# A change to a kernel

A Trainium2 kernel in Tile. Each change is traced through the code before it is run; then its result is given, and at the end why.

## The inputs

The reference program's inputs, by name, type and shape:

~~~text
x: float32 [4, 32, 128, 128]
L0_conv_norm1_w: float32 [1]
L0_conv_norm1_b: float32 [1]
L0_conv_Kcw: float32 [1, 32, 32, 17, 2]
L0_conv_Ksw: float32 [32, 1]
L0_conv_Qcw: float32 [1, 32, 32, 17, 2]
L0_conv_Qsw: float32 [32, 1]
L0_conv_Vcw: float32 [1, 32, 32, 17, 2]
L0_conv_Vsw: float32 [32, 1]
L0_conv_Pcw: float32 [32, 1, 64, 33, 2]
L0_conv_Psw: float32 [1, 32]
L0_conv_attn_w: float32 [1]
L0_conv_attn_b: float32 [1]
L0_conv_norm2_w: float32 [1]
L0_conv_norm2_b: float32 [1]
L0_conv_m0cw: float32 [1, 1, 64, 33, 2]
L0_conv_m0sw: float32 [1, 1]
L0_conv_m1cw: float32 [1, 1, 64, 33, 2]
L0_conv_m1sw: float32 [1, 1]
L0_conv_mon_w: float32 [1]
L0_conv_mon_b: float32 [1]
L1_attn_W1: float32 [256, 16]
L1_attn_b1: float32 [16]
L1_attn_w2: float32 [16, 1]
L1_attn_b2: float32 [1]
L1_ffn_router_w: float32 [128, 8]
L1_ffn_router_b: float32 [8]
L1_ffn_expert_w: float32 [8, 128, 128]
L1_ffn_expert_b: float32 [8, 128]
~~~

## The kernel

This version passes the check below. Parts that the changes do not touch are left out, as marked.

~~~python
import numpy as np
import concourse.bass as bass
import concourse.tile as tile
from concourse import mybir
from concourse.masks import make_identity
F32 = mybir.dt.float32
AF = mybir.ActivationFunctionType
ALU = mybir.AluOpType
AX = mybir.AxisListType
PSUM = bass.MemoryType.PSUM
P = 128
B, T, H, C = 4, 32, 128, 128
NH = 32
KX, KY = 64, 33
KA = 17
GI = 8
NPIX = H * C
A = 16
GROUP_SIZES = (6, 5, 5)
DSCALE = 128.0
NE = 8
IC = 1024
NB = IC // P
QC = 512
QB = QC // P
(N1W, N1B, AW, AB, N2W, N2B, MW, MB, S0, S1, B2) = range(11)
B1, W2, RB = 11, 27, 43
NSMALL = 51
def _constants():
    w = np.arange(P)
    kx = np.concatenate([np.arange(32), np.arange(-32, 0)])
    ky = np.arange(KY)
    th = 2 * np.pi / P
    c, s = np.cos(th * np.outer(w, kx)), np.sin(th * np.outer(w, kx))
    rows = np.concatenate([c, -s, -c], 1)
    inv_rows = np.concatenate([c.T, -s.T], 0)
    angle = th * np.outer(w, ky)
    cc, cs = np.cos(angle), np.sin(angle)
    cols1 = np.concatenate([cc[:, 32:33], cs, cc, -cs], 1) / NPIX
    cols2 = np.concatenate([0 * cc[:, :1], -cc, cs, cc], 1) / NPIX
    twice = np.where(ky == 0, 1.0, 2.0)[:, None]
    re, im = twice * cc.T, -twice * cs.T
    inv_cols = np.concatenate([re, im], 0)
    p = np.arange(P)
    same = (p[:, None] % 32 == np.arange(32)[None, :]).astype(np.float64)
# ... lines 46 to 50 left out
    comb[:, :, 2] = -comb[:, :, 0]
    halves = np.concatenate([np.eye(64), np.eye(64)], 0)
    group = (p[:, None] // 4 == p[None, :] // 4) / (4.0 * NPIX / C * T)
    of_group = p[:, None] // 4 == np.arange(32)[None, :]
    by_p = np.concatenate(
        [rows, inv_rows, cols1, cols2, same, block, comb.reshape(P, 96), halves, group, of_group / 4],
        1,
    )
    return by_p.astype(np.float32), inv_cols.astype(np.float32)
NX = 1 + 3 * KY
NCONST = 192 + 128 + 2 * NX + 32 + 4 + 96 + 64 + P + 32
NM = KX * KY
NK = 13
def _signs():
    groups = []
    a = 0
    for m in GROUP_SIZES:
        s = np.zeros((A + 1, 2**m), np.float32)
        for n in range(2**m):
            for i in range(m):
                s[a + i, n] = -1.0 if n >> i & 1 else 1.0
        groups.append(s)
        a += m
    groups[0][A] = 1.0
    return np.concatenate(groups, 1)
def _inv_std(nc, small, out, var, eps, nhalf):
    n = out.shape[1]
    ve = small.tile([P, n], F32, name="ve", tag=f"ve{n}")
    nc.vector.tensor_scalar(ve, var, eps, None, ALU.add)
    nc.gpsimd.tensor_tensor(out, ve, nhalf.to_broadcast([P, n]), ALU.pow)
def layer0(
    tc, x, kcw, qcw, vcw, pcw, m0cw, m1cw, mcol0, heads, small_row, by_p, inv_cols, dram, x1
):
    nc = tc.nc
    pools = [tc.tile_pool(name="l0_const", bufs=1), tc.tile_pool(name="l0_ps", bufs=2, space=PSUM)]
    pools.append(tc.tile_pool(name="l0_x", bufs=2))
    const, ps, images = (p.__enter__() for p in pools)
    def load(b):
        xt = images.tile([P, T, C], F32, name=f"x_{b}", tag="x")
        for g in range(0, T, GI):
            eng = nc.sync if g % 16 == 0 else nc.scalar
            eng.dma_start(out=xt[:, g : g + GI], in_=x[b, g : g + GI].rearrange("t w c -> w t c"))
        return xt
    loaded = load(0)
    cst = const.tile([P, NCONST], F32, name="cst")
    nc.sync.dma_start(out=cst, in_=by_p)
    icol = const.tile([2 * KY, P], F32, name="icol")
    nc.sync.dma_start(out=icol, in_=inv_cols)
    at = [0]
    def columns(n):
        at[0] += n
        return cst[:, at[0] - n : at[0]]
    rows = columns(192)
    inv = columns(128)
    cols1, cols2 = columns(NX), columns(NX)
    same, block = columns(32), columns(4)
    comb, halves, group, of_group = columns(96), columns(64), columns(P), columns(32)
    par = const.tile([P, NSMALL], F32, name="par")
    nc.sync.dma_start(out=par, in_=small_row.partition_broadcast(P))
    ident = const.tile([P, P], F32, name="ident")
    make_identity(nc, ident)
    mean_w = const.tile([P, P], F32, name="mean_w")
    nc.vector.memset(mean_w, 0.5 / P)
    one_of_8 = const.tile([P, 39], F32, name="one_of_8")
    nc.vector.memset(one_of_8, 0.0)
    nc.vector.memset(one_of_8[:, 7:8], 1.0)
    ones = const.tile([P, P], F32, name="ones")
    nc.vector.memset(ones, 1.0)
    mcw, energy, cross = [], [], []
    for n, src in enumerate((m0cw, m1cw)):
        t = const.tile([P, KY, 2], F32, name=f"mcw{n}_raw", tag="mcw_raw")
        m = const.tile([P, 2], F32, name=f"mcol{n}")
        for half in range(2):
            rows_h = slice(half * KX, (half + 1) * KX)
            nc.scalar.dma_start(out=t[rows_h], in_=src)
            nc.scalar.dma_start(out=m[rows_h], in_=mcol0[n])
        w = const.tile([P, 2, KY], F32, name=f"mcw{n}")
        nc.vector.tensor_copy(w, t.rearrange("p y r -> p r y"))
        mcw.append(w)
        sq = const.tile([P, 2, KY], F32, name=f"msq{n}")
        nc.vector.tensor_mul(sq, w, w)
        en = const.tile([P, KY], F32, name=f"energy{n}")
        nc.vector.tensor_tensor(en, sq[:, 0], sq[:, 1], ALU.add)
        lone = const.tile([P, 1], F32, name=f"lone{n}")
        nc.vector.tensor_scalar(lone, en[:, 0:1], 0.5, None, ALU.mult)
        nc.vector.tensor_scalar(en, en, 2.0, None, ALU.mult)
        h = const.tile([P, 2], F32, name=f"hermitian{n}")
# ... lines 138 to 140 left out
        cr = const.tile([P, KY], F32, name=f"cross{n}")
# ... lines 142 to 145 left out
        for r in (0, 64):
            nc.vector.tensor_copy(en[r + 32 : r + 33, 0:1], lone[r + 32 : r + 33])
            for v in (en, cr):
                nc.vector.memset(v[r : r + 1, 0:1], 0.0)
        energy.append(en)
        cross.append(cr)
    w_re = const.tile([P, KA, NH], F32, name="w_re")
    w_im = const.tile([P, KA, NH], F32, name="w_im")
    qk = const.tile([NH, NH], F32, name="qk")
    gb = const.tile([P, 2, 2, NM], F32, name="gb")
    hs = const.tile([NH, 4], F32, name="hs")
    nc.scalar.dma_start(out=hs, in_=heads)
    ks, qs, vs, psw = (hs[:, i : i + 1] for i in range(4))
    pv = const.tile([2 * NH, 1], F32, name="pv")
    nc.scalar.dma_start(out=pv[:NH], in_=heads[:, 2:3])
    nc.scalar.dma_start(out=pv[NH:], in_=heads[:, 2:3])
    psw2 = const.tile([2 * NH, 1], F32, name="psw2")
# ... lines 163 to 165 left out
    work = [
        tc.tile_pool(name="l0_grp", bufs=2),
        tc.tile_pool(name="l0_small", bufs=1),
        tc.tile_pool(name="l0_modes", bufs=1),
# ... lines 170 to 173 left out
    def evacuate(out, in_):
        flip[0] = (flip[0] + 1) % 3
        if flip[0]:
            nc.scalar.copy(out, in_)
        else:
            nc.vector.tensor_copy(out, in_)
    def per_image(name):
        return small.tile([P, T], F32, name=name, tag=name)
    def scalars(op, name, a, b):
        out = per_image(name)
        if isinstance(b, float) or b.shape[1] == 1:
            nc.vector.tensor_scalar(out, a, b, None, op)
        else:
            nc.vector.tensor_tensor(out, a, b, op)
        return out
    def inv_std(name, var, n=T):
        ve, r, t = (one(f"{name}{k}", n) for k in ("_ve", "", "_t"))
        nc.vector.tensor_scalar(ve, var, 1e-5, None, ALU.add)
        nc.scalar.activation(r, ve, AF.Ln)
        nc.scalar.activation(r, r, AF.Exp, scale=-0.5)
        nc.vector.tensor_mul(t, r, r)
        nc.vector.tensor_mul(t, t, ve)
        nc.vector.tensor_scalar(t, t, -0.5, 1.5, ALU.mult, ALU.add)
        nc.vector.tensor_mul(r, r, t)
        return r, ve
    def stats(name, st):
        pk = small.tile([P, 2, T], F32, name="pk", tag="pk")
        sq = small.tile([P, T, 2], F32, name="pk_sq", tag="pk_sq")
# ... lines 202 to 208 left out
        m = ps.tile([P, 2, T], F32, name="m", tag="wide")
# ... lines 210 to 215 left out
    def forward(images, c1, c2, take, change=None):
        n = c1.shape[1]
        z = grp.tile([P, GI, 192], F32, name="z", tag="z")
        for k in range(0, GI, 2):
            pz = ps.tile([P, 2, 192], F32, name="pz", tag="a")
# ... lines 221 to 225 left out
        for k in range(0, GI, 4):
            px = ps.tile([P, 4, n], F32, name="px", tag="b")
# ... lines 228 to 231 left out
    def inverse(spec, take):
        for k in range(0, GI, 4):
            pv2 = ps.tile([2 * KY, 4, P], F32, name="pv2", tag="a")
            for j in range(4):
                nc.tensor.matmul(pv2[:, j], spec[:, k + j], inv, start=True, stop=True)
            v = grp.tile([2 * KY, 4, P], F32, name="v", tag="v", bufs=3)
            evacuate(v, pv2)
            four = ps.tile([P, 4, C], F32, name="four", tag="b")
            for j in range(4):
                nc.tensor.matmul(four[:, j], v[:, j], icol, start=True, stop=True)
            take(k, four)
    def logarithms():
        tc.keep_in_program_order(nc.scalar.preload_act_table_set("natural_log_exp_and_others"))
    logarithms()
    GROUPS = range(0, T, GI)
    def sums(name, matrix, src):
        m = ps.tile(list(src.shape), F32, name=name, tag="wide")
        nc.tensor.matmul(m, matrix, src, start=True, stop=True)
        return m
    def one(name, n=1):
        return small.tile([P, n], F32, name=name, tag=name)
    def image_sums(b, xt):
        rows8 = ps.tile([64, 4, C], F32, name="rows8", tag="wide")
        for g in GROUPS:
            xx2 = grp.tile([P, GI, C], F32, name="xx2", tag="pr", bufs=6)
# ... lines 257 to 267 left out
        ev = grp.tile([64, 4, C], F32, name="ev", tag="v", bufs=3)
        nc.scalar.copy(ev, rows8)
        s12 = ps.tile([P, 2, 512], F32, name="s12", tag="wide")[:, :, :T]
# ... lines 271 to 274 left out
        sv = small.tile([P, 2, T], F32, name="sv", tag="pk_sq")
# ... lines 276 to 284 left out
        gr, _ = inv_std("gn_r", gv, 1)
        gs = one("gs")
        nc.vector.tensor_mul(gs, gm, gr)
        both = small.tile([P, 2, 32], F32, name="both", tag="both")
        nc.vector.tensor_scalar(both[:, 0], of_group, gr, None, ALU.mult)
        nc.vector.tensor_scalar(both[:, 1], of_group, gs, -1.0, ALU.mult, ALU.mult)
        by_group = small.tile([P, 2, 32], F32, name="by_group", tag="by_group")
        nc.vector.tensor_copy(by_group, sums("bg", ones, both))
        n = 1 + 2 * KY
        colg = small.tile([P, 2, n], F32, name="colg", tag="colg")
# ... lines 295 to 306 left out
        y12 = small.tile([P, 2, T], F32, name="y12", tag="pk")
# ... lines 308 to 318 left out
        yr, _ = inv_std("n1_r", yv)
# ... lines 320 to 322 left out
    prep_pool = tc.tile_pool(name="l0_prep", bufs=1)
    prep = prep_pool.__enter__()
    def padded(src, name, tag):
        raw = prep.tile([NH, 32, KA, 2], F32, name=f"{name}_raw", tag="raw", bufs=2)
        nc.sync.dma_start(out=raw, in_=src)
        out = []
        for ri in range(2):
            t = prep.tile([NH, KX, KA], F32, name=f"{name}_{ri}", tag=f"{tag}_{ri}")
# ... lines 331 to 333 left out
            c0 = prep.tile([NH, KX], F32, name=f"{name}_c0_{ri}", tag=f"c0_{ri}")
# ... lines 335 to 346 left out
    t1 = prep.tile([NH, KX, KA], F32, name="t1")
    t2 = prep.tile([NH, KX, KA], F32, name="t2")
    wd = prep.tile([NH, KA, 2, KX], F32, name="wd", tag="wd")
    for part, (a, b, c, d, op) in enumerate(
        (
            (q_re, k_re, q_im, k_im, ALU.add),
            (q_im, k_re, q_re, k_im, ALU.subtract),
        )
    ):
# ... lines 356 to 362 left out
        dst = (w_re, w_im)[part]
        for y0 in range(0, KA, 16):
            n = min(16, KA - y0)
            pt = ps.tile([P, 16, NH], F32, name="pt", tag="a")
# ... lines 367 to 374 left out
    qk1 = prep.tile([NH, 1], F32, name="qk1")
    nc.vector.tensor_scalar(qk1, qs, ks, 128.0, ALU.mult, ALU.mult)
    qkd = prep.tile([NH, NH], F32, name="qkd")
    nc.vector.tensor_scalar(qkd, ident[:NH, :NH], qk1, None, ALU.mult)
    ones_n = prep.tile([NH, NH], F32, name="ones_n")
    nc.vector.memset(ones_n, 1.0)
    pq = ps.tile([NH, NH], F32, name="pq", tag="a")
    nc.tensor.matmul(pq, ones_n, qkd, start=True, stop=True)
    nc.vector.tensor_copy(qk, pq)
    def spectra_of_images(b, xt, normed):
        _, colg, m128, ysc = normed
        n = 1 + 2 * KY
        xx = modes.tile([P, T, n], F32, name=f"xx_{b}", tag="xx")
        for g in GROUPS:
            def scaled(k, px):
                i = slice(g + k, g + k + 4)
                nc.vector.tensor_tensor(
                    xx[:, i], px, ysc[:, i].unsqueeze(2).to_broadcast([P, 4, n]), ALU.mult
                )
            def less_mean(z):
                nc.vector.tensor_scalar(z[:, :, 0], z[:, :, 0], m128, None, ALU.subtract)
                nc.vector.tensor_scalar(z[:, :, P], z[:, :, P], m128, None, ALU.add)
# ... lines 397 to 401 left out
        xd = dram.tile([T, 2, KX, KY], F32, name=f"xd_{b}")
        for part in range(2):
# ... lines 404 to 407 left out
        xm = modes.tile([P, 2 * KA, T], F32, name=f"xm_{b}", tag="xm")
# ... lines 409 to 413 left out
    def value_weights():
        v_re, v_im = padded(vcw, "v", "k")
        pw = prep.tile([NH, KX, KY, 2], F32, name="pw")
        nc.sync.dma_start(out=pw, in_=pcw)
        p1 = prep.tile([NH, KX, KA], F32, name="p1", tag="q_0")
        nc.vector.tensor_scalar(p1, pw[:, :, :KA, 0], psw, None, ALU.add)
        gd = dram.tile([2, NH, NM], F32, name="gd")
        for ri, (b, d, op) in enumerate(
            ((v_re, v_im, ALU.subtract), (v_im, v_re, ALU.add))
        ):
            g = prep.tile([NH, KX, KY], F32, name=f"g{ri}", tag="wd")
# ... lines 425 to 435 left out
    def attention_weights(b, front):
        xx, xm, _ = front
        xs = per_image("xs")
        nc.vector.tensor_copy(xs, xx[:, :, 0])
        xp = ps.tile([P, KA, T], F32, name="xp", tag="wide")
# ... lines 441 to 443 left out
        so = ps.tile([T, T], F32, name="so", tag="wide")
# ... lines 445 to 449 left out
        sod = grp.tile([T, T, T], F32, name="sod", tag="pr", bufs=6)
# ... lines 451 to 456 left out
        sp = ps.tile([P, T, 16], F32, name="sp", tag="b")
        for yy in range(KA):
            xs_p = xp[:, yy].unsqueeze(2).to_broadcast(tt)
            xs_s = xm[:, yy].unsqueeze(2).to_broadcast(tt)
            pa = grp.tile(tt, F32, name="pa", tag="pr", bufs=6)
            pb = grp.tile(tt, F32, name="pb", tag="pr", bufs=6)
# ... lines 463 to 478 left out
        spt = grp.tile([P, T, 16], F32, name="spt", tag="v", bufs=3)
        nc.scalar.copy(spt, sp)
        nn = [2 * NH, T, 16]
        sc = ps.tile(nn, F32, name="sc", tag="wide")
# ... lines 483 to 497 left out
        ph = grp.tile(nn, F32, name="ph", tag="pr", bufs=6)
        mx = small.tile([2 * NH, 16], F32, name="mx", tag="mx")
# ... lines 500 to 502 left out
        sm = small.tile([2 * NH, 16], F32, name="sm", tag="mx")
# ... lines 504 to 506 left out
        prd = dram.tile([2, T, 16, T], F32, name=f"prd_{b}")
        pr = big.tile([P, 4, 2, T], F32, name=f"pr_{b}", tag="prob")
# ... lines 509 to 524 left out
    work = [tc.tile_pool(name="l0_big", bufs=1), tc.tile_pool(name="l0_xb", bufs=4)]
# ... lines 526 to 528 left out
    for b in range(B):
        xt = loaded
        by_group, _, _, ysc = normed
# ... lines 532 to 537 left out
        for h in range(2):
            r = slice(32 * h, 32 * h + 32)
            cm = ps.tile([P, T, 16], F32, name="cm", tag="a")
            nc.tensor.matmul(cm, pv[r].to_broadcast([NH, P]), ph[r], start=True, stop=True)
            cd = grp.tile([P, T, 16], F32, name="cd", tag="v", bufs=3)
# ... lines 543 to 547 left out
        bd = small.tile([P, 4, T], F32, name="bd", tag="bd")
# ... lines 549 to 554 left out
        q = big.tile([P, T, C], F32, name=f"q_{b}", tag="q")
        def skips(c0):
            px = ps.tile([P, 4, P], F32, name="pxt", tag="a")
# ... lines 558 to 566 left out
            xq = grp.tile([P, 4, P], F32, name="xq", tag="v", bufs=3)
# ... lines 568 to 576 left out
            sk = ps.tile([P, 16, T], F32, name="sk", tag="b")
# ... lines 578 to 582 left out
        rs = big.tile([P, KX, KY], F32, name=f"rs_{b}", tag="rs")
        at_c = 0
        for x0 in range(0, KX, NK):
            nk = min(NK, KX - x0)
            m = nk * KY
            po = ps.tile([P, NK * KY], F32, name="po", tag="a")[:, :m]
            for i in range(4):
                xb = late.tile([P, 2, NK * KY], F32, name="xb", tag="xb")[:, :, :m]
# ... lines 591 to 598 left out
                xw = ps.tile([P, 2, 512], F32, name="xw", tag="wide")[:, :, :m]
                for r in range(2):
                    nc.scalar.copy(xw[:, r], xb[:, r])
                for k in range(2):
                    for ri in range(2):
                        u = grp.tile([P, 2, NK * KY], F32, name="u", tag="pr", bufs=6)[:, :, :m]
# ... lines 605 to 622 left out
        yf = big.tile([P, T, 2, KY], F32, name=f"yf_{b}", tag="spec")
        for y0 in range(0, KY, 8):
            n = min(8, KY - y0)
            py = ps.tile([P, 8, 2, T], F32, name="py", tag="b")
# ... lines 627 to 636 left out
        st = grp.tile([P, T, 6], F32, name="st", tag="st")
        for g in GROUPS:
            def add_p(k, four):
                i = slice(g + k, g + k + 4)
                nc.vector.tensor_tensor(q[:, i], q[:, i], four, ALU.add)
                for t in range(g + k, g + k + 4):
                    nc.vector.bn_stats(st[:, t], q[:, t])
            inverse(yf[:, g : g + GI].rearrange("p t r y -> p t (r y)"), add_p)
        qm, qv = stats("q", st)
        qr, _ = inv_std("q_r", qv)
# ... lines 647 to 649 left out
        r2, _ = inv_std("r2", va)
# ... lines 651 to 653 left out
        def add_attention(g):
            for t in range(g, g + GI):
                nc.vector.scalar_tensor_tensor(
                    xr[:, t], q[:, t], ra[:, t : t + 1], xr[:, t], ALU.mult, ALU.add
                )
        def spectra(layer, src):
            w = mcw[layer]
            spec = big.tile([P, T, 2 * KY], F32, name="spec", tag="spec")
            sq = big.tile([P, 2, T, KY], F32, name="sqx", tag=("y", "rs")[layer])
            shape = [P, 4, 2, KY]
            def over_modes(ri):
                return w[:, ri].unsqueeze(1).unsqueeze(1).to_broadcast(shape)
            def halves(t):
                return t.rearrange("p t (r y) -> p t r y", r=2)
            for g in GROUPS:
                def weighted(k, px):
                    i = slice(g + k, g + k + 4)
                    part = grp.tile([P, 4, 2 * KY], F32, name="part", tag="part", bufs=3)
                    nc.scalar.activation(sq[:, 0, i], px[:, :, KY : 2 * KY], AF.Square)
                    nc.vector.tensor_tensor(
                        halves(spec[:, i]), halves(px[:, :, KY:]), over_modes(0), ALU.mult
                    )
                    nc.vector.tensor_tensor(
                        halves(part), halves(px[:, :, : 2 * KY]), over_modes(1), ALU.mult
                    )
                    nc.gpsimd.tensor_tensor(spec[:, i], spec[:, i], part, ALU.add)
# ... lines 680 to 682 left out
        def weighed(name, sq, weights):
            t = sq[:, 1]
            nc.vector.tensor_tensor(
                t, sq[:, 0], weights.unsqueeze(1).to_broadcast([P, T, KY]), ALU.mult
            )
            s = per_image(f"{name}_s")
            nc.vector.tensor_reduce(s, t, AX.X, ALU.add)
            m = ps.tile([P, T], F32, name="ms", tag="wide")
            nc.tensor.matmul(m, ones, s, start=True, stop=True)
            out = per_image(name)
            nc.vector.tensor_copy(out, m)
            return out
# ... lines 695 to 698 left out
        r0, ve = inv_std("r0", v0)
# ... lines 700 to 705 left out
        gl = big.tile([P, T, C], F32, name=f"g_{b}", tag="y")
        st = grp.tile([P, T, 6], F32, name="st", tag="st")
        for g in GROUPS:
            def gelu(k, four):
                for j in range(4):
# ... lines 711 to 714 left out
                    nc.scalar.activation(
# ... lines 716 to 718 left out
                        bias=hb[:, t : t + 1],
                        scale=hs0[:, t : t + 1],
                    )
                    nc.vector.bn_stats(st[:, t], gl[:, t])
# ... lines 723 to 733 left out
        r1, _ = inv_std("r1", v1)
# ... lines 735 to 742 left out
        rm, _ = inv_std("rm", v1)
# ... lines 744 to 753 left out
        for g in GROUPS:
            i = slice(g, g + GI)
            for t in range(g, g + GI):
                nc.scalar.activation(
# ... lines 758 to 760 left out
                    bias=cq[:, t : t + 1],
                    scale=c2[:, t : t + 1],
                )
            nc.gpsimd.tensor_tensor(xr[:, i], xr[:, i], gl[:, i], ALU.add)
            def last(k, four):
                for j in range(4):
                    t = g + k + j
                    nc.vector.scalar_tensor_tensor(
                        xr[:, t], four[:, j], c3[:, t : t + 1], xr[:, t], ALU.mult, ALU.add
                    )
            inverse(spec[:, i], last)
            nc.sync.dma_start(out=x1[b, i].rearrange("t w c -> w t c"), in_=xr[:, i])
    for p in reversed(pools):
        p.__exit__(None, None, None)
def layer1(tc, x1, w1t_in, signs, vec17, expert_w, expert_b, router_w, small_row, out):
    nc = tc.nc
    nblk = T
    pools = [
        tc.tile_pool(name="l1_const", bufs=1),
        tc.tile_pool(name="l1_keys", bufs=2),
        tc.tile_pool(name="l1_work", bufs=2),
        tc.tile_pool(name="l1_small", bufs=2),
        tc.tile_pool(name="l1_ps", bufs=1, space=PSUM),
    ]
    const, keys, work, small, ps = (p.__enter__() for p in pools)
    tc.keep_in_program_order(nc.scalar.preload_act_table_set("natural_log_exp_and_others"))
    ident = const.tile([P, P], F32, name="ident1")
    make_identity(nc, ident)
    par = const.tile([P, NSMALL], F32, name="par1")
    nc.sync.dma_start(out=par, in_=small_row.partition_broadcast(P))
    nhalf = const.tile([P, 1], F32, name="nhalf1")
    nc.vector.memset(nhalf, -0.5)
    wr = const.tile([P, NE], F32, name="wr")
    nc.sync.dma_start(out=wr, in_=router_w)
    we = const.tile([P, NE, C], F32, name="we")
    nc.scalar.dma_start(out=we, in_=expert_w.rearrange("e d c -> d e c"))
    later = const.tile([P, 2, P], F32, name="later")
    nc.gpsimd.memset(later, 1.0)
    nc.gpsimd.affine_select(
        out=later,
        in_=later,
# ... lines 802 to 807 left out
    rank = const.tile([P, NE], F32, name="rank")
    for e in range(NE):
        nc.vector.memset(rank[:, e : e + 1], float(NE - e))
    centre = const.tile([P, P + 1], F32, name="centre")
# ... lines 812 to 814 left out
    def misc(name):
        banks.append(banks.pop(0))
        return ps.tile([P, 512], F32, name=name, tag=banks[-1])
    mean = const.tile([P, P], F32, name="mean")
    nc.vector.memset(mean, 1.0 / C)
    eb = work.tile([P, NE, C], F32, name="eb", tag="xt", bufs=1)
# ... lines 821 to 824 left out
    for w, row in (
        (wr, par[:, RB : RB + NE]),
        (we[:, :4].rearrange("p e c -> p (e c)"), eb[:, :4].rearrange("p e c -> p (e c)")),
        (we[:, 4:].rearrange("p e c -> p (e c)"), eb[:, 4:].rearrange("p e c -> p (e c)")),
    ):
# ... lines 830 to 834 left out
    sg = const.tile([A + 1, P], F32, name="sg")
    nc.sync.dma_start(out=sg, in_=signs)
    w1t = const.tile([A, 2, P], F32, name="w1t")
    nc.sync.dma_start(out=w1t, in_=w1t_in)
    v17 = const.tile([A + 1, 2], F32, name="v17")
    nc.sync.dma_start(out=v17, in_=vec17)
    mq, mk = (const.tile([P, P], F32, name=n) for n in ("mq", "mk"))
    for s, dst in ((0, mq), (1, mk)):
        pm = misc("pm")
        nc.tensor.matmul(pm[:, :P], w1t[:, s], sg[:A], start=True, stop=True)
        nc.vector.tensor_copy(dst, pm[:, :P])
    pv = misc("pv")
    nc.tensor.matmul(pv[:, :2], sg, v17, start=True, stop=True)
    sgv = const.tile([P, 2], F32, name="sgv")
    nc.vector.tensor_copy(sgv, pv[:, :2])
    one = const.tile([P, 1], F32, name="one1")
    nc.vector.memset(one, 1.0)
    pc = misc("pc")
    for k, m in enumerate((mk, mq)):
        nc.tensor.matmul(pc[:, k : k + 1], m, one, start=True, stop=True)
    off = const.tile([P, 2], F32, name="off")
    nc.vector.tensor_scalar(off, pc[:, :2], -1.0, None, ALU.mult)
    nc.vector.tensor_tensor(off[:, 0:1], off[:, 0:1], sgv[:, 0:1], ALU.add)
    kbias, qbias = off[:, 0:1], off[:, 1:2]
    kmul = const.tile([P, 1], F32, name="kmul")
    nc.vector.tensor_scalar(kmul, sgv[:, 1:2], 1.0 / DSCALE, None, ALU.mult)
    NONE, SOME, KEEPS, KEPT, LATER = range(5)
    gap = (LATER, 0.0, 0.0, lambda: None)
    def norm_pieces(src, dst, nb, beside=True):
        st = small.tile([P, NB, 6], F32, name="st", tag="ln_st", bufs=3)
        mv = small.tile([P, NB, 2], F32, name="mv", tag="ln_mv", bufs=3)
        r = small.tile([P, NB], F32, name="r", tag="ln_r", bufs=3)
        mr = small.tile([P, NB], F32, name="mr", tag="ln_mr", bufs=3)
        engine = nc.gpsimd if beside else nc.vector
        def stats(k0):
            for k in range(k0, k0 + 2):
                nc.vector.bn_stats(st[:, k], src[:, k])
        def aggregate(k0):
            for k in range(k0, k0 + 4):
                nc.vector.bn_aggr(mv[:, k], st[:, k])
        def scale():
            v = slice(0, nb)
            engine.tensor_scalar(r[:, v], mv[:, v, 1], 1e-5, None, ALU.add)
            nc.gpsimd.tensor_tensor(r[:, v], r[:, v], nhalf.to_broadcast([P, nb]), ALU.pow)
            engine.tensor_tensor(mr[:, v], mv[:, v, 0], r[:, v], ALU.mult)
            engine.tensor_scalar(mr[:, v], mr[:, v], 1.0, None, ALU.subtract)
        def apply(k0):
            for k in range(k0, k0 + 2):
                engine.tensor_scalar(
                    dst[:, k], src[:, k], r[:, k : k + 1], mr[:, k : k + 1], ALU.mult, ALU.subtract
                )
        sums = [(NONE, 0.6, 0.0, lambda k=k: stats(k)) for k in range(0, nb, 2)]
        after = [(NONE, 0.6, 0.0, lambda k=k: aggregate(k)) for k in range(0, nb, 4)]
        after += [gap, (NONE, 0.0, 2.3, scale), gap]
        for k in range(0, nb, 2):
            after += [(NONE, 0.0, 1.6, lambda k=k: apply(k)), gap]
        return sums, after
    def transpose_half(src, xt, h):
        pt = misc("pt")
        for j in range(4):
            nc.tensor.transpose(pt[:, j * P : (j + 1) * P], src[:, 4 * h + j, :], ident)
        nc.vector.tensor_copy(xt[:, h * 512 : (h + 1) * 512], pt)
    def prepare(b, i0, own, beside):
        kx, ke, kf = own
        xc = work.tile([P, NB, C], F32, name="xc", tag="xc", bufs=4)
        nc.sync.dma_start(out=xc, in_=x1[b, i0 : i0 + NB].rearrange("t w c -> w t c"))
        own_kx = kx[:, i0 : i0 + NB]
        xt = work.tile([P, IC], F32, name="xt", tag="xt", bufs=1)
        qe, qf = (work.tile([P, IC], F32, name=n, tag=n, bufs=3) for n in ("qe", "qf"))
        def exchange(dst, src):
            nc.sync.dma_start(out=dst[:64], in_=src[64:])
            nc.sync.dma_start(out=dst[64:], in_=src[:64])
        def as_keys(h):
            i = slice(i0 * P + h * 512, i0 * P + (h + 1) * 512)
            pz = misc("pz")
            nc.tensor.matmul(pz, mk, xt[:, h * 512 : (h + 1) * 512], start=True, stop=True)
            nc.scalar.activation(ke[:, i], pz, AF.Exp, bias=kbias)
            ks = work.tile([P, 512], F32, name="ks", tag="ks", bufs=1)
            nc.gpsimd.tensor_scalar(ks, ke[:, i], kmul, None, ALU.mult)
            exchange(kf[:, i], ks)
        def as_queries(h):
            i = slice(h * 512, (h + 1) * 512)
            pz = misc("pz")
            nc.tensor.matmul(pz, mq, xt[:, i], start=True, stop=True)
            nc.scalar.activation(qe[:, i], pz, AF.Exp, bias=qbias)
            exchange(qf[:, i], qe[:, i])
        load = [(NONE, 0.0, 0.0, lambda: None), gap] * 2
        sums, after = norm_pieces(xc, own_kx, NB, beside)
        pieces = [(SOME, 0.7, 0.0, lambda h=h: transpose_half(own_kx, xt, h)) for h in range(2)]
        for h in range(2):
            pieces.append((SOME, 0.0, 1.6, lambda h=h: as_keys(h)))
            pieces.append((SOME, 0.0, 0.0, lambda h=h: as_queries(h)))
        return (qe, qf), load + sums + after, pieces
    def finish(b, i0, nb, att, last=False):
        fe = [P, nb, NE]
        def over_e(t):
            return t.unsqueeze(2).to_broadcast(fe)
        def stat(tag):
            return small.tile([P, NB], F32, name=tag, tag=tag)[:, :nb]
        xc = work.tile([P, NB, C], F32, name="xc", tag="xc", bufs=4)
        nc.sync.dma_start(out=xc[:, :nb], in_=x1[b, i0 : i0 + nb].rearrange("t w c -> w t c"))
        def attention(k0):
            pa = misc("pa")[:, : 2 * (C + 1)].rearrange("p (k c) -> p k c", c=C + 1)
# ... lines 938 to 942 left out
            rden = small.tile([P, 2, 1], F32, name="rden", tag="rden")
            nc.vector.tensor_scalar(rden, pa[:, :, C:], 1e-10, None, ALU.add)
            nc.vector.reciprocal(rden, rden)
            for k in range(2):
                nc.vector.scalar_tensor_tensor(
                    xc[:, k0 + k], pa[:, k, :C], rden[:, k], xc[:, k0 + k], ALU.mult, ALU.add
                )
        x2 = work.tile([P, NB, C], F32, name="x2", tag="x2", bufs=1)
        x2t = work.tile([P, IC], F32, name="x2t", **(dict(tag="r", bufs=3) if last else dict(tag="x2t")))
        hot1, hot2, wgt = (
            small.tile([P, NB, NE], F32, name=n, tag=n, bufs=3)[:, :nb] for n in ("hot1", "hot2", "wgt")
        )
        top1, top2, vm, w1 = (stat(n) for n in ("top1", "top2", "vm", "w1"))
        at = {}
        def greatest(top, hot):
            pl, v = at["pl"], at["v"]
            nc.vector.tensor_reduce(top, pl, AX.X, ALU.max)
            nc.vector.tensor_tensor(v, pl, over_e(top), ALU.is_equal)
            nc.vector.tensor_tensor(v, v, rank.unsqueeze(1).to_broadcast(fe), ALU.mult)
            nc.vector.tensor_reduce(vm, v, AX.X, ALU.max)
            nc.vector.tensor_tensor(hot, v, over_e(vm), ALU.is_equal)
        def first():
            bank = misc("pl")
            at["pl"], at["v"] = (
                bank[:, i * nb * NE : (i + 1) * nb * NE].rearrange("p (k e) -> p k e", e=NE)
                for i in range(2)
            )
            pl = at["pl"]
            for k in range(nb):
                nc.tensor.matmul(pl[:, k], x2t[:, k * P : (k + 1) * P], wr, start=True, stop=True)
            greatest(top1, hot1)
            nc.vector.scalar_tensor_tensor(pl, hot1, -1e30, pl, ALU.mult, ALU.add)
        def second():
            greatest(top2, hot2)
            nc.gpsimd.tensor_tensor(top2, top2, top1, ALU.subtract)
        def share():
            nc.scalar.activation(top2, top2, AF.Exp)
            nc.scalar.activation(w1, top2, AF.Ln, bias=one)
            nc.scalar.activation(w1, w1, AF.Exp, scale=-1.0)
        def weights():
            nc.gpsimd.tensor_tensor(top2, top2, w1, ALU.mult)
            nc.gpsimd.tensor_tensor(hot1, hot1, over_e(w1), ALU.mult)
            nc.gpsimd.tensor_tensor(hot2, hot2, over_e(top2), ALU.mult)
            nc.gpsimd.tensor_tensor(wgt, hot1, hot2, ALU.add)
        def experts(k, e0):
            px = misc("px").rearrange("p (e c) -> p e c", c=C)
            nc.tensor.matmul(
                px, x2t[:, k * P : (k + 1) * P], we[:, e0 : e0 + 4], start=True, stop=True
            )
            for e in range(4):
                nc.vector.scalar_tensor_tensor(
                    xc[:, k], px[:, e], wgt[:, k, e0 + e : e0 + e + 1], xc[:, k], ALU.mult, ALU.add
                )
            if k == nb - 1 and e0:
                nc.sync.dma_start(
                    out=out[b, i0 : i0 + nb].rearrange("t w c -> w t c"), in_=xc[:, :nb]
                )
        pieces = [(NONE, 0.0, 0.0, lambda: None), gap] * 2
        sums, after = norm_pieces(xc, x2, nb)
        for k in range(0, nb, 2):
            pieces += [(SOME, 1.1, 0.0, lambda k=k: attention(k)), sums[k // 2]]
        pieces += after
        pieces += [
            (SOME, 0.7, 0.0, lambda h=h: transpose_half(x2, x2t, h)) for h in range(nb // 4)
        ]
        pieces += [(KEEPS, 1.4, 0.0, first), (KEPT, 1.2, 0.2, second), gap]
        pieces += [(NONE, 0.0, 0.0, share), gap, (NONE, 0.0, 1.1, weights), gap]
        pieces += [
            (SOME, 1.4, 0.0, lambda k=k, e=e: experts(k, e))
            for k in range(nb)
            for e in range(0, NE, 4)
        ]
        return pieces
    chunks = [(b, i0) for b in range(B) for i0 in range(0, nblk, NB)]
    units = []
    for c, (b, i0) in enumerate(chunks):
        for h in range(2):
            j0 = i0 + h * QB
            for jb in range(j0 + 1):
                units.append((c, h, False, ((jb, h, 0, 0, QC),)))
            if h == 0:
                both = (j0 + 2, 0, 2 * P, 0, 2 * P), (j0 + 2 + QB, 1, 2 * P, 2 * P, QC)
                units.append((c, h, False, both))
            units.append((c, h, True, ((j0 + 1, h, P, P, QC), (j0 + 3, h, 3 * P, 0, P))))
    state = {}
    sums = {}
    live = {}
    def begin(c, beside=True):
        b, i0 = chunks[c]
        if i0 == 0:
            own = (keys.tile([P, nblk, C], F32, name=f"kx_{b}", tag="kx"),) + tuple(
                keys.tile([P, nblk * P], F32, name=f"{n}_{b}", tag=n) for n in ("ke", "kf")
            )
        else:
            own = state[c - 1][0]
        qs, norm, pieces = prepare(b, i0, own, beside)
        state[c] = (own, qs)
        return norm, pieces
    def operands(u, part):
        c, _, _, parts = units[u]
        k, q = state[c][0][1 + part], state[c][1][part]
        for g, r0, n in ((0, 0, 64), (1, 64, 32), (2, 96, 32)):
            r0 = (r0 + 64 * part) % P
            for n_part, (jb, h, q0, c0, c1) in enumerate(parts):
                j = slice(jb * P, (jb + 1) * P)
                i = h * QC + q0
                yield g, n_part, c0, c1, k[r0 : r0 + n, j], q[r0 : r0 + n, i : i + c1 - c0]
    PARTS = slice(1, 3), slice(0, 1)
    def two_parts(name):
        return [
            ps.tile([P, g.stop - g.start, 512], F32, name=f"{name}{k}", tag=f"{name}{k}")
            for k, g in enumerate(PARTS)
        ]
    def groups_of(parts):
        return parts[1][:, 0], parts[0][:, 0], parts[0][:, 1]
    def products(u):
        todo = []
        if u < len(units):
            live[u, "d"] = two_parts("d")
            dst = groups_of(live[u, "d"])
            todo += [(dst[g][:, c0:c1], g, p, k, q) for g, p, c0, c1, k, q in operands(u, 0)]
        if 0 <= u - 1 < len(units):
            live[u - 1, "n"] = two_parts("n")
            dst_n = groups_of(live[u - 1, "n"])
            todo += [
                (dst_n[g][:, c0:c1], g, p, k, q) for g, p, c0, c1, k, q in operands(u - 1, 1)
            ]
        for o, _, _, k, q in sorted(todo, key=lambda t: (t[1] == 0, t[2])):
            nc.tensor.matmul(o, k, q, start=True, stop=True)
    kept = []
    def attend(u):
        c, h, is_last, parts = units[u]
        kx = state[c][0][0]
        if parts[0][0] == 0:
            sums[c, h] = ps.tile([P, 512], F32, name="po", tag="o")
        e = live.pop((u, "e"))
        todo = [(e, *part) for part in parts]
        if h:
            todo += kept
            kept.clear()
        for e, jb, of, q0, c0, c1 in todo:
            if of != h:
                kept.append((e, jb, of, q0, c0, c1))
                continue
            nc.tensor.matmul(
                sums[c, h][:, q0 : q0 + c1 - c0],
                kx[:, jb],
                e[:, c0:c1],
                start=jb == 0,
                stop=is_last and q0 > 2 * P,
                skip_group_check=True,
            )
        if is_last:
            att = work.tile([P, QC], F32, name="att", tag="att", bufs=6)
            nc.vector.tensor_copy(att, sums[c, h])
            sums[c, h] = att
    first_unit = [min(u for u, v in enumerate(units) if v[0] == c) for c in range(len(chunks))]
    starts = [
        (max(0, first_unit[max(0, c - 2)] + 4) if c > 1 else 0, c, first_unit[c] - 1)
        for c in range(1, len(chunks))
    ]
    norm, pieces = begin(0, beside=False)
    norm_1, todo = begin(1, beside=False)
    for piece in norm + pieces + norm_1:
        piece[-1]()
    starts.pop(0)
    end, ended, ending, keeper = first_unit[1] - 1, [], [], []
    with tc.manual_schedule():
        for u in range(len(units) + 4):
            products(u)
            if u < len(units):
                r = work.tile([P, 3, QC], F32, name="r", tag="r", bufs=3)
                live[u, "r"] = r
                for g, d in zip(PARTS, live.pop((u, "d"))):
                    nc.scalar.activation(r[:, g], d, AF.Ln, scale=1.0 / DSCALE)
            if 0 <= u - 1 < len(units):
                v = u - 1
                r, n = live.pop((v, "r")), live.pop((v, "n"))
                for g, part in zip(PARTS, n):
                    nc.vector.tensor_tensor(r[:, g], part, r[:, g], ALU.mult)
                e = work.tile([P, QC], F32, name="e", tag="e", bufs=5)
                live[v, "e"] = e
                nc.gpsimd.tensor_tensor(e, r[:, 0], r[:, 1], ALU.add)
                nc.gpsimd.tensor_tensor(e, e, r[:, 2], ALU.add)
            if u < len(units):
                r = live[u, "r"]
                nc.scalar.activation(r, r, AF.Exp, scale=-1.0)
            if 0 <= u - 2 < len(units):
                c, h, _, parts = units[u - 2]
                e = live[u - 2, "e"]
                nc.scalar.activation(e, e, AF.Exp)
                if parts[0][0] >= chunks[c][1] + h * QB:
                    width = 2 * P if parts[-1][1] != h else P
                    own = e[:, : len(parts) * width].rearrange("p (k c) -> p k c", c=width)[:, :, :P]
                    nc.gpsimd.tensor_tensor(own, own, later[:, : len(parts)], ALU.mult)
            if 0 <= u - 4 < len(units):
                attend(u - 4)
                c, h, is_last, _ = units[u - 4]
                if is_last and c == len(chunks) - 1:
                    b, i0 = chunks[c]
                    ending.append((b, i0 + h * QB, QB, [sums[c, h]]))
                elif is_last and h == 1:
                    ending.append((*chunks[c], NB, [sums[c, h] for h in range(2)]))
            if starts and u >= starts[0][0] and not todo:
                _, c, end = starts.pop(0)
                todo = sum(begin(c), [])
            if ending and (not ended or len(ended) == 1 and len(ended[0]) <= 2 * NB):
                ended.append(finish(*ending.pop(0)))
            hurry = sum(p[0] in (SOME, LATER) for p in todo) + 6 > end - u
            queues = sorted(ended, key=lambda p: len(p) <= 2 * NB)
            queues.insert(0 if hurry else 2, todo)
            pe, dve, pool = False, 0.0, 0.0
            for pieces in queues:
                while pieces:
                    kind, t_dve, t_pool, piece = pieces[0]
                    if kind == LATER:
                        pieces.pop(0)
                        break
                    if kind and pe or dve + t_dve > 1.8 or pool and pool + t_pool > 1.7:
                        break
                    if kind in (SOME, KEEPS) and keeper and keeper[0] is not pieces:
                        break
                    pe, dve, pool = pe or kind > 0, dve + t_dve, pool + t_pool
                    if kind in (KEEPS, KEPT):
                        keeper = [pieces] if kind == KEEPS else []
                    pieces.pop(0)
                    piece()
            ended = [p for p in ended if p]
        banks += ["n1", "d1", "n0", "d0"]
        while ended and len(ended[-1]) > 2 * NB:
            ended[0 if len(ended) > 1 and ended[0] else -1].pop(0)[-1]()
        ended.insert(0, finish(*ending.pop(0), last=True))
        while ended:
            for pieces in ended:
                pieces.pop(0)[-1]()
                while pieces and pieces[0][0] in (LATER, KEPT):
                    pieces.pop(0)[-1]()
            ended = [p for p in ended if p]
    for p in reversed(pools):
        p.__exit__(None, None, None)
def kernel(**inputs):
# ... lines 1184 to 1188 left out
    row = [l0[k] for k in ("norm1_w", "norm1_b", "attn_w", "attn_b", "norm2_w", "norm2_b")]
# ... lines 1190 to 1192 left out
    arrays = {
# ... lines 1194 to 1200 left out
        "mcol0": np.stack([l0[k][0, 0, -np.arange(KX) % KX, 0] for k in ("m0cw", "m1cw")]),
        "heads": np.concatenate(heads, 1),
        "small_row": np.concatenate([r.reshape(-1) for r in row]),
        "by_p": by_p,
        "inv_cols": inv_cols,
# ... lines 1206 to 1220 left out
    t = {
        k[3:]: nc.dram_tensor(k, v.shape, mybir.dt.from_np(v.dtype), kind="ExternalInput").ap()
        for k, v in arrays.items()
    }
    out = nc.dram_tensor("out", (B, T, H, C), F32, kind="ExternalOutput").ap()
    with tile.TileContext(nc) as tc, tc.tile_pool(
        name="dram", bufs=1, space=bass.MemoryType.DRAM
    ) as dram:
        x1 = dram.tile([B, T, H, C], F32, name="x1")
# ... lines 1230 to 1245 left out
~~~

## The check

Each version is built for the chip and then run in the instruction-level simulator with its race detector on. The run must end, and the outputs must be finite and agree with the reference within bounds. A version can fail by a data race, a semaphore race, a deadlock, NaN or inf, wrong values, a read of memory that it has not written, or a refusal by the build. The simulator fills memory that was never written with NaN and refuses most reads of bytes that still belong to an earlier tile. Tile gives a tile its slot at its first write; tiles of one tag take their slots in the order in which the code first writes them, while other ready work may be reordered; a deadlock over slots is found when the kernel is built.

## Change 1, to the kernel above

~~~diff
--- before.py
+++ after.py
@@ -72,7 +72,8 @@
         groups.append(s)
         a += m
     groups[0][A] = 1.0
-    return np.concatenate(groups, 1)
+    first, second, third = groups
+    return np.concatenate([first[:, :32], second, first[:, 32:], third], 1)
 def _inv_std(nc, small, out, var, eps, nhalf):
     n = out.shape[1]
     ve = small.tile([P, n], F32, name="ve", tag=f"ve{n}")
@@ -777,7 +778,7 @@
     nblk = T
     pools = [
         tc.tile_pool(name="l1_const", bufs=1),
-        tc.tile_pool(name="l1_keys", bufs=2),
+        tc.tile_pool(name="l1_keys", bufs=6),
         tc.tile_pool(name="l1_work", bufs=2),
         tc.tile_pool(name="l1_small", bufs=2),
         tc.tile_pool(name="l1_ps", bufs=1, space=PSUM),
@@ -857,7 +858,7 @@
     nc.vector.tensor_tensor(off[:, 0:1], off[:, 0:1], sgv[:, 0:1], ALU.add)
     kbias, qbias = off[:, 0:1], off[:, 1:2]
     kmul = const.tile([P, 1], F32, name="kmul")
-    nc.vector.tensor_scalar(kmul, sgv[:, 1:2], 1.0 / DSCALE, None, ALU.mult)
+    nc.vector.tensor_scalar(kmul, sgv[:, 1:2], -1.0 / DSCALE, None, ALU.mult)
     NONE, SOME, KEEPS, KEPT, LATER = range(5)
     gap = (LATER, 0.0, 0.0, lambda: None)
     def norm_pieces(src, dst, nb, beside=True):
@@ -898,29 +899,28 @@
         kx, ke, kf = own
         xc = work.tile([P, NB, C], F32, name="xc", tag="xc", bufs=4)
         nc.sync.dma_start(out=xc, in_=x1[b, i0 : i0 + NB].rearrange("t w c -> w t c"))
-        own_kx = kx[:, i0 : i0 + NB]
         xt = work.tile([P, IC], F32, name="xt", tag="xt", bufs=1)
         qe, qf = (work.tile([P, IC], F32, name=n, tag=n, bufs=3) for n in ("qe", "qf"))
-        def exchange(dst, src):
-            nc.sync.dma_start(out=dst[:64], in_=src[64:])
-            nc.sync.dma_start(out=dst[64:], in_=src[:64])
         def as_keys(h):
-            i = slice(i0 * P + h * 512, i0 * P + (h + 1) * 512)
+            i = slice(h * 512, (h + 1) * 512)
             pz = misc("pz")
-            nc.tensor.matmul(pz, mk, xt[:, h * 512 : (h + 1) * 512], start=True, stop=True)
+            nc.tensor.matmul(pz, mk, xt[:, i], start=True, stop=True)
             nc.scalar.activation(ke[:, i], pz, AF.Exp, bias=kbias)
             ks = work.tile([P, 512], F32, name="ks", tag="ks", bufs=1)
             nc.gpsimd.tensor_scalar(ks, ke[:, i], kmul, None, ALU.mult)
-            exchange(kf[:, i], ks)
+            nc.sync.dma_start(out=kf[:64, i], in_=ke[64:, i])
+            nc.sync.dma_start(out=kf[64:, i], in_=ks[:64])
+            nc.sync.dma_start(out=ke[64:, i], in_=ks[64:])
         def as_queries(h):
             i = slice(h * 512, (h + 1) * 512)
             pz = misc("pz")
             nc.tensor.matmul(pz, mq, xt[:, i], start=True, stop=True)
             nc.scalar.activation(qe[:, i], pz, AF.Exp, bias=qbias)
-            exchange(qf[:, i], qe[:, i])
+            nc.sync.dma_start(out=qf[:64, i], in_=qe[64:, i])
+            nc.sync.dma_start(out=qf[64:, i], in_=qe[:64, i])
         load = [(NONE, 0.0, 0.0, lambda: None), gap] * 2
-        sums, after = norm_pieces(xc, own_kx, NB, beside)
-        pieces = [(SOME, 0.7, 0.0, lambda h=h: transpose_half(own_kx, xt, h)) for h in range(2)]
+        sums, after = norm_pieces(xc, kx, NB, beside)
+        pieces = [(SOME, 0.7, 0.0, lambda h=h: transpose_half(kx, xt, h)) for h in range(2)]
         for h in range(2):
             pieces.append((SOME, 0.0, 1.6, lambda h=h: as_keys(h)))
             pieces.append((SOME, 0.0, 0.0, lambda h=h: as_queries(h)))
@@ -948,7 +948,7 @@
                     xc[:, k0 + k], pa[:, k, :C], rden[:, k], xc[:, k0 + k], ALU.mult, ALU.add
                 )
         x2 = work.tile([P, NB, C], F32, name="x2", tag="x2", bufs=1)
-        x2t = work.tile([P, IC], F32, name="x2t", **(dict(tag="r", bufs=3) if last else dict(tag="x2t")))
+        x2t = work.tile([P, IC], F32, name="x2t", **(dict(tag="r", bufs=6) if last else dict(tag="x2t")))
         hot1, hot2, wgt = (
             small.tile([P, NB, NE], F32, name=n, tag=n, bufs=3)[:, :nb] for n in ("hot1", "hot2", "wgt")
         )
@@ -1028,51 +1028,55 @@
     sums = {}
     live = {}
     def begin(c, beside=True):
-        b, i0 = chunks[c]
-        if i0 == 0:
-            own = (keys.tile([P, nblk, C], F32, name=f"kx_{b}", tag="kx"),) + tuple(
-                keys.tile([P, nblk * P], F32, name=f"{n}_{b}", tag=n) for n in ("ke", "kf")
-            )
-        else:
-            own = state[c - 1][0]
-        qs, norm, pieces = prepare(b, i0, own, beside)
+        own = (keys.tile([P, NB, C], F32, name=f"kx_{c}", tag="kx"),) + tuple(
+            keys.tile([P, IC], F32, name=f"{n}_{c}", tag=n) for n in ("ke", "kf")
+        )
+        qs, norm, pieces = prepare(*chunks[c], own, beside)
         state[c] = (own, qs)
         return norm, pieces
+    def of_chunk(c, jb):
+        return c - chunks[c][1] // NB + jb // NB
+    ROWS = (((0, 0), (1, 32)), ((0, 0), (2, 32))), (((0, 64), (2, 96)), ((0, 64), (1, 96)))
     def operands(u, part):
         c, _, _, parts = units[u]
-        k, q = state[c][0][1 + part], state[c][1][part]
-        for g, r0, n in ((0, 0, 64), (1, 64, 32), (2, 96, 32)):
-            r0 = (r0 + 64 * part) % P
+        for turn, rows in enumerate(ROWS[part]):
+            q = state[c][1][turn]
             for n_part, (jb, h, q0, c0, c1) in enumerate(parts):
-                j = slice(jb * P, (jb + 1) * P)
+                k = state[of_chunk(c, jb)][0][1 + turn]
+                j = slice(jb % NB * P, (jb % NB + 1) * P)
                 i = h * QC + q0
-                yield g, n_part, c0, c1, k[r0 : r0 + n, j], q[r0 : r0 + n, i : i + c1 - c0]
-    PARTS = slice(1, 3), slice(0, 1)
+                for g, r0 in rows:
+                    r = slice(r0, r0 + 32)
+                    yield g, (n_part, turn), c0, c1, k[r, j], q[r, i : i + c1 - c0]
+    PARTS = {"d": (slice(0, 2), slice(2, 3)), "n": (slice(1, 3), slice(0, 1))}
     def two_parts(name):
         return [
             ps.tile([P, g.stop - g.start, 512], F32, name=f"{name}{k}", tag=f"{name}{k}")
-            for k, g in enumerate(PARTS)
+            for k, g in enumerate(PARTS[name])
         ]
-    def groups_of(parts):
-        return parts[1][:, 0], parts[0][:, 0], parts[0][:, 1]
+    def groups_of(name, parts):
+        places = {}
+        for g, t in zip(PARTS[name], parts):
+            for k in range(g.start, g.stop):
+                places[(1, 0, 2)[k]] = t[:, k - g.start]
+        return places
     def products(u):
         todo = []
         if u < len(units):
             live[u, "d"] = two_parts("d")
-            dst = groups_of(live[u, "d"])
+            dst = groups_of("d", live[u, "d"])
             todo += [(dst[g][:, c0:c1], g, p, k, q) for g, p, c0, c1, k, q in operands(u, 0)]
         if 0 <= u - 1 < len(units):
             live[u - 1, "n"] = two_parts("n")
-            dst_n = groups_of(live[u - 1, "n"])
+            dst_n = groups_of("n", live[u - 1, "n"])
             todo += [
                 (dst_n[g][:, c0:c1], g, p, k, q) for g, p, c0, c1, k, q in operands(u - 1, 1)
             ]
-        for o, _, _, k, q in sorted(todo, key=lambda t: (t[1] == 0, t[2])):
-            nc.tensor.matmul(o, k, q, start=True, stop=True)
+        for o, g, (_, turn), k, q in sorted(todo, key=lambda t: t[2]):
+            nc.tensor.matmul(o, k, q, start=turn == 0 or g > 0, stop=turn == 1 or g > 0)
     kept = []
     def attend(u):
         c, h, is_last, parts = units[u]
-        kx = state[c][0][0]
         if parts[0][0] == 0:
             sums[c, h] = ps.tile([P, 512], F32, name="po", tag="o")
         e = live.pop((u, "e"))
@@ -1086,7 +1090,7 @@
                 continue
             nc.tensor.matmul(
                 sums[c, h][:, q0 : q0 + c1 - c0],
-                kx[:, jb],
+                state[of_chunk(c, jb)][0][0][:, jb % NB],
                 e[:, c0:c1],
                 start=jb == 0,
                 stop=is_last and q0 > 2 * P,
@@ -1107,30 +1111,33 @@
         piece[-1]()
     starts.pop(0)
     end, ended, ending, keeper = first_unit[1] - 1, [], [], []
+    exponents = [work.tile([P, 4, QC], F32, name="r", tag="r", bufs=6) for _ in range(2)]
     with tc.manual_schedule():
         for u in range(len(units) + 4):
             products(u)
             if u < len(units):
-                r = work.tile([P, 3, QC], F32, name="r", tag="r", bufs=3)
+                r = exponents.pop(0)
                 live[u, "r"] = r
-                for g, d in zip(PARTS, live.pop((u, "d"))):
+                for g, d in zip(PARTS["d"], live.pop((u, "d"))):
                     nc.scalar.activation(r[:, g], d, AF.Ln, scale=1.0 / DSCALE)
             if 0 <= u - 1 < len(units):
                 v = u - 1
                 r, n = live.pop((v, "r")), live.pop((v, "n"))
-                for g, part in zip(PARTS, n):
+                exponents.append(work.tile([P, 4, QC], F32, name="r", tag="r", bufs=6))
+                for g, part in zip(PARTS["n"], n):
                     nc.vector.tensor_tensor(r[:, g], part, r[:, g], ALU.mult)
-                e = work.tile([P, QC], F32, name="e", tag="e", bufs=5)
+                e = exponents[-1][:, 3]
                 live[v, "e"] = e
-                nc.gpsimd.tensor_tensor(e, r[:, 0], r[:, 1], ALU.add)
-                nc.gpsimd.tensor_tensor(e, e, r[:, 2], ALU.add)
+                nc.gpsimd.tensor_tensor(e, r[:, 1], r[:, 2], ALU.add)
+                nc.gpsimd.tensor_tensor(e, e, r[:, 0], ALU.add)
             if u < len(units):
-                r = live[u, "r"]
+                r = live[u, "r"][:, : 4 if u >= 2 else 3]
                 nc.scalar.activation(r, r, AF.Exp, scale=-1.0)
             if 0 <= u - 2 < len(units):
                 c, h, _, parts = units[u - 2]
                 e = live[u - 2, "e"]
-                nc.scalar.activation(e, e, AF.Exp)
+                if u >= len(units):
+                    nc.scalar.activation(e, e, AF.Exp, scale=-1.0)
                 if parts[0][0] >= chunks[c][1] + h * QB:
                     width = 2 * P if parts[-1][1] != h else P
                     own = e[:, : len(parts) * width].rearrange("p (k c) -> p k c", c=width)[:, :, :P]
~~~

### Trace

1. Hunks in order.
- `_signs`: columns reordered to G0[:32], G1, G0[32:], G2, where Gn is sign group n.
- `l1_keys` bufs 2 to 6.
- `kmul` changes sign.
- `prepare`: per-chunk `kx`, `ke`, `kf`; three SBUF-to-SBUF DMAs in `as_keys`, one of them writing `ke[64:]`; two in `as_queries`.
- `x2t` (last): tag `r`, bufs 6.
- `begin`, `of_chunk`, `ROWS`, `operands`, `PARTS`, `groups_of`: key tiles per chunk, 32-row operands, PSUM tags d0, d1, n0, n1.
- `products`: new sort key, new start and stop flags.
- `attend`: `kx` taken by chunk.
- Main loop: `r` becomes [P, 4, QC] with bufs 6, tag `e` goes, `e` lives in plane 3, and the two Exp activations merge.

2. Key and query contents. The new column order of `mk` and `mq`, and so the row order of `ke`, `ks` and `qe`, is 0-31 G0a, 32-63 G1, 64-95 G0b, 96-127 G2. Write K for plain keys and S for K times `kmul`.
- `kf[:64]` = K of G0b, G2.
- `kf[64:]` = S of G0a, G1.
- `ke[:64]` = K of G0a, G1.
- `ke[64:]` = S of G0b, G2.
- `qf` = G0b, G2, G0a, G1.

The third DMA overwrites `ke[64:, i]`, which the first DMA and the GpSimd multiply read. Both are reads of the same tile traced earlier, so Tile's write-after-read tracking places semaphores there. Queue order is not what is relied on. All 128 rows of both column halves get written.

3. Operands. For part 0, turn 0 uses `ke`/`qe` rows 0-31 (g0, G0a) and rows 32-63 (g1, G1). Turn 1 uses `kf`/`qf` rows 0-31 (g0, G0b) and rows 32-63 (g2, G2). All are plain K, so these are denominators. For part 1, turn 0 uses `ke`/`qe` rows 64 (g0, S G0b) and 96 (g2, S G2). Turn 1 uses `kf`/`qf` rows 64 (g0, S G0a) and 96 (g1, S G1). The numerators are complete, and key rows match query rows in group.

The signs come from the host array, and `sgv`, `off`, `kmul` follow `sg` column by column. The call to `_signs` lies in the left-out part of `kernel`. `groups[0][A] = 1.0` moves with both halves of G0.

4. Row tiles and banks. The Trainium skill, page "PSUM — Partial Sum Buffer", states that writes from different row tiles must not reach one bank at once. Does a bank now receive two row tiles?
- `groups_of` maps plane k to group (1, 0, 2)[k].
- For d: d0 plane 0 is g1 (row 32), d0 plane 1 is g0 (row 0 in both turns), d1 is g2 (row 32).
- For n: n0 plane 0 is k=1, g0 (row 64 in both turns); n0 plane 1 is g2 (row 96); n1 is g1 (row 96).
- Each plane is 512 fp32, one bank, and each bank has a single row tile.

The bank count stays at 2+1+2+1. The final `banks += ["n1", "d1", "n0", "d0"]` still names existing tags.

5. Accumulation flags. The sort key is `(n_part, turn)`. In a two-part unit, the g0 bank sees part 0 start (columns 0:256), part 0 accumulate with stop, part 1 start (256:512), part 1 accumulate. The second start clears the bank's bits only after the first group has closed, and it leaves the data. Groups g1 and g2 are single matmuls with start and stop. The last unit has columns 128:512 and 0:128 and behaves the same way. Every column is overwritten before it is added to.

6. Planes of `r`. Ln writes `r[:, 0:2]` from d0 (g1, g0) and `r[:, 2:3]` from d1 (g2), so the planes are g1, g0, g2. The multiply pairs n0 (g0, g2) with `r[:, 1:3]` (g0, g2) and n1 (g1) with `r[:, 0:1]` (g1). The groups match. The sum of the three planes is now negative through `kmul`, and `scale=-1.0` restores the sign. Only the order of fp32 additions differs.

7. The `exponents` queue. Call the initial tiles T0 and T1.
- u=0 pops T0, Exp on 3 planes.
- u=1 pops T1 and appends T2; e(0) goes to T2 plane 3; Exp on 3 planes of T1, leaving its unwritten plane 3 unread.
- u=2 pops T2, Ln fills planes 0-2, Exp covers 4 planes and so exponentiates e(0), written at u=1. The mask on `live[0, "e"]` follows in the same trip, after that Exp, as before.
- In general T_u holds r(u) and e(u-2).

With N units, trips N and N+1 have no merged Exp, and `if u >= len(units)` handles e(N-2) in T_N and e(N-1) in T_{N+1}. T_N is appended at u=N-1 and T_{N+1} at u=N, so each e gets exactly one Exp.

8. Slots of tag `r`. T_k is first written at trip k-1 and last read by `attend(k-2)` at trip k+2, or by the GpSimd adds at k+1. Does `kept` stretch this? The `both` unit w is followed by the last unit w+1 (h=0), then w+2 (h=1), which drains `kept`. So T_{w+2} lives until trip w+6. The write of T_{w+7} in trip w+6 comes before that `attend`. Live tiles are then T_{w+2} (kept), T_{w+4} (read this trip), T_{w+5}, T_{w+6}, T_{w+7}. T_{w+3} was finished at trip w+5. That is five tiles, and the span T_{w+2} to T_{w+7} is six even in strict rotation. T_{w+8} is written at trip w+7, after the release. Six slots suffice. The last `x2t` (4 KiB) is written after the loop, when the tiles are finished.

9. Slots of the key tags. `of_chunk(5, 3)` = 5 - 1 + 0 = 4, and `of_chunk(7, 31)` = 7 - 3 + 3 = 7 with `jb % NB` = 7. In `both`, jb = i0+2 and i0+6 stay within the chunk. `begin(c)` fires no earlier than `first_unit[c-2] + 4`.
- Chunk 4 begins during chunk 2, with 0-3 live: five slots.
- Chunk 5 begins during chunk 3: six slots.
- Chunk 6 begins at `first_unit[4] + 4`. The last unit of chunk 3 is `first_unit[4] - 1`, attended at trip `first_unit[4] + 3`, one trip earlier. Batch 0's four slots have all their readers traced by then.

No slot cycle forms. `finish` reads `att` and `x1`; lines 938 to 942 of `attention` are left out.

10. SBUF per partition. Keys before: 3 tags × 16 KiB × 2 = 96 KiB. After: 3 × 4 KiB × 6 = 72 KiB. `r` before: 3 × 6 KiB plus `e` 5 × 2 KiB = 28 KiB. After: 6 × 8 KiB = 48 KiB. The net change is -24 + 20 = -4 KiB, so the total shrinks.

11. Legality. Matmul operands start at partitions 0, 32, 64 or 96 with 32 rows, key and query alike, which fits the tile positions in the Trainium skill, page "TensorE: Matmul & The Clock Gate". GpSimd touches SBUF only. The merged activation is 2048 contiguous SBUF elements. It now depends on the GpSimd sum of the trip before, a backward dependency within one tile.

12. Weighing. Groups, signs, flags, slots and space all close. The riskiest new access is the accumulating g0 matmul in a bank that two parts share, closed by `sorted(todo, key=lambda t: t[2])`, which finishes one part before the next starts. Next come the tight slot counts of steps 8 and 9, and the overwrite of `ke[64:, i]`. The version is expected to pass.

Verdict before the run: it passes the check (chance of passing: 80 in 100).

### Result

The version passed the check. It also gave the right result on a Trainium2 chip.

## Why change 1 passed

A near version failed with a data race:

~~~text
PsumBankConflict: PSUM bank conflict (core 0): PE WRITE(d1_9604) and the earlier PE WRITE(d1_9604) both use PSUM bank 3, partitions 0-31, and nothing orders them: the earlier instruction is PE instruction #4007 and engine PE is only synchronized with PE instructions through #4006. PSUM collision: two Tensor Engine matmuls from different row tiles (stationary operands at SBUF partitions 0 and 32, tiling mode 32x128) write the same PSUM bank quadrant (partitions 0-127 and 0-127) without ordering. The PE array runs different row tiles of one tiling mode concurrently; on trn2 this is NRT error 1004 (PSUM_COLLISION) at 4 or more fp32 columns per matmul and silently wrong sums at 1-2 columns.
[cut]
~~~

From that version to this one (the hunks that bear on the fault; 3 others are left out):

~~~diff
--- before.py
+++ after.py
@@ -73,5 +73,6 @@
         a += m
     groups[0][A] = 1.0
-    return np.concatenate(groups, 1)
+    first, second, third = groups
+    return np.concatenate([first[:, :32], second, first[:, 32:], third], 1)
 def _inv_std(nc, small, out, var, eps, nhalf):
     n = out.shape[1]
@@ -911,5 +909,7 @@
             ks = work.tile([P, 512], F32, name="ks", tag="ks", bufs=1)
             nc.gpsimd.tensor_scalar(ks, ke[:, i], kmul, None, ALU.mult)
-            exchange(kf[:, i], ks)
+            nc.sync.dma_start(out=kf[:64, i], in_=ke[64:, i])
+            nc.sync.dma_start(out=kf[64:, i], in_=ks[:64])
+            nc.sync.dma_start(out=ke[64:, i], in_=ks[64:])
         def as_queries(h):
             i = slice(h * 512, (h + 1) * 512)
@@ -917,5 +917,6 @@
             nc.tensor.matmul(pz, mq, xt[:, i], start=True, stop=True)
             nc.scalar.activation(qe[:, i], pz, AF.Exp, bias=qbias)
-            exchange(qf[:, i], qe[:, i])
+            nc.sync.dma_start(out=qf[:64, i], in_=qe[64:, i])
+            nc.sync.dma_start(out=qf[64:, i], in_=qe[:64, i])
         load = [(NONE, 0.0, 0.0, lambda: None), gap] * 2
         sums, after = norm_pieces(xc, kx, NB, beside)
@@ -1036,38 +1037,42 @@
     def of_chunk(c, jb):
         return c - chunks[c][1] // NB + jb // NB
+    ROWS = (((0, 0), (1, 32)), ((0, 0), (2, 32))), (((0, 64), (2, 96)), ((0, 64), (1, 96)))
     def operands(u, part):
         c, _, _, parts = units[u]
-        q = state[c][1][part]
-        for g, r0, n in ((0, 0, 32), (0, 32, 32), (1, 64, 32), (2, 96, 32)):
-            first = (r0 in (0, 64)) if part == 0 else (r0 in (32, 96))
-            r0 = (r0 + 64 * part) % P
+        for turn, rows in enumerate(ROWS[part]):
+            q = state[c][1][turn]
             for n_part, (jb, h, q0, c0, c1) in enumerate(parts):
-                k = state[of_chunk(c, jb)][0][1 + part]
+                k = state[of_chunk(c, jb)][0][1 + turn]
                 j = slice(jb % NB * P, (jb % NB + 1) * P)
                 i = h * QC + q0
-                yield g, (not first, n_part), c0, c1, k[r0 : r0 + n, j], q[r0 : r0 + n, i : i + c1 - c0]
-    PARTS = slice(1, 3), slice(0, 1)
+                for g, r0 in rows:
+                    r = slice(r0, r0 + 32)
+                    yield g, (n_part, turn), c0, c1, k[r, j], q[r, i : i + c1 - c0]
+    PARTS = {"d": (slice(0, 2), slice(2, 3)), "n": (slice(1, 3), slice(0, 1))}
     def two_parts(name):
         return [
             ps.tile([P, g.stop - g.start, 512], F32, name=f"{name}{k}", tag=f"{name}{k}")
-            for k, g in enumerate(PARTS)
+            for k, g in enumerate(PARTS[name])
         ]
-    def groups_of(parts):
-        return parts[1][:, 0], parts[0][:, 0], parts[0][:, 1]
+    def groups_of(name, parts):
+        places = {}
+        for g, t in zip(PARTS[name], parts):
+            for k in range(g.start, g.stop):
+                places[(1, 0, 2)[k]] = t[:, k - g.start]
+        return places
     def products(u):
         todo = []
         if u < len(units):
             live[u, "d"] = two_parts("d")
-            dst = groups_of(live[u, "d"])
+            dst = groups_of("d", live[u, "d"])
             todo += [(dst[g][:, c0:c1], g, p, k, q) for g, p, c0, c1, k, q in operands(u, 0)]
         if 0 <= u - 1 < len(units):
             live[u - 1, "n"] = two_parts("n")
-            dst_n = groups_of(live[u - 1, "n"])
+            dst_n = groups_of("n", live[u - 1, "n"])
             todo += [
                 (dst_n[g][:, c0:c1], g, p, k, q) for g, p, c0, c1, k, q in operands(u - 1, 1)
             ]
-        for o, _, w, k, q in sorted(todo, key=lambda t: t[2]):
-            acc = _ == 0
-            nc.tensor.matmul(o, k, q, start=not w[0] or not acc, stop=w[0] or not acc)
+        for o, g, (_, turn), k, q in sorted(todo, key=lambda t: t[2]):
+            nc.tensor.matmul(o, k, q, start=turn == 0 or g > 0, stop=turn == 1 or g > 0)
     kept = []
     def attend(u):
~~~

The weakest place is group 0, whose 64 rows are now contracted as two 32-row matmuls into one bank. The rule comes from the Trainium skill, page "PSUM — Partial Sum Buffer": matmuls from different row tiles must not write one bank at once. The message agrees, and shows that order on the PE queue does not separate such a pair.

The near version yielded `(0, 0, 32), (0, 32, 32)`, and its `groups_of` sent group 0 to `parts[1][:, 0]`, which is `d1`. That is the pair in the message: two writes to `d1_9604`, stationary operands at partitions 0 and 32. The original kernel was safe there because `(0, 0, 64)` was a single matmul.

`ROWS` closes the hazard. Group 0 sits at row 0 in both turns for `d` and at row 64 in both turns for `n`. Groups 1 and 2, at rows 32 or 96, have banks of their own. The two halves of group 0 can share a row because `_signs` returns `first[:, :32], second, first[:, 32:], third`, and the DMAs into `kf[:64, i]`, `kf[64:, i]`, `qf[:64, i]` and `qf[64:, i]` move each half by 64 partitions. The right result on the chip supports this.

The trace in hindsight. Step 4 decided it, by listing one row tile for each of the six banks. One word is wrong: step 6 calls the sum of the three planes negative, but `kmul` only flips its sign, and the printed code does not fix which sign it has; the conclusion about `scale=-1.0` stands. Step 12 ranked the shared accumulation first, while the near version failed on the hazard of step 4. Step 3 left the call to `_signs` to the left-out `kernel`, and step 9 left `attention` untraced. The pass settles these, along with the slot counts of steps 8 and 9 and the ordering of the overwrite of `ke[64:, i]` in step 2.

To carry over. When a contraction is split into 32-row matmuls that accumulate in one PSUM bank, list the start partition of the stationary operand for every matmul into each bank, and check that matmuls that nothing orders never bring two row tiles of one tiling mode to the same bank quadrant.
